# A change to a kernel

A Trainium2 kernel in raw Bass. Each change is traced through the code before it is run; then its result is given, and at the end why.

## The inputs

From the reference program:

~~~python
kernel_name = 'mk_xattn_ffn_d2_seqx_r8_4cc5ed'
~~~

The reference program's inputs, by name, type and shape:

~~~text
x: float32 [32, 128, 128]
ctx_1024: float32 [32, 128, 128]
mask_BxSxS2_ik1: int32 [32, 128, 128]
L0_xattn_Wq: float32 [128, 128]
L0_xattn_Wk: float32 [128, 128]
L0_xattn_Wv: float32 [128, 128]
L0_xattn_Wo: float32 [128, 128]
L0_ffn_W1: float32 [512, 128]
L0_ffn_b1: float32 [512]
L0_ffn_W2: float32 [128, 512]
L0_ffn_b2: float32 [128]
L1_xattn_Wq: float32 [128, 128]
L1_xattn_bq: float32 [128]
L1_xattn_Wk: float32 [32, 128]
L1_xattn_bk: float32 [32]
L1_xattn_Wv: float32 [32, 128]
L1_xattn_bv: float32 [32]
L1_xattn_Wo: float32 [128, 128]
L1_xattn_bo: float32 [128]
L1_xattn_ln_g: float32 [128]
L1_xattn_ln_b: float32 [128]
L1_ffn_wg_red: float32 [16, 128]
L1_ffn_wg: float32 [8, 16]
L1_ffn_w1: float32 [8, 128, 512]
L1_ffn_b1: float32 [8, 512]
L1_ffn_w2: float32 [8, 512, 128]
L1_ffn_b2: float32 [8, 128]
~~~

## The kernel

This version passes the check below. Parts that the changes do not touch are left out, as marked.

~~~python
from contextlib import ExitStack
import numpy as np
import concourse.bass as bass
from concourse import mybir
ALU = mybir.AluOpType
ACT = mybir.ActivationFunctionType
AX = mybir.AxisListType
F32 = mybir.dt.float32
BF16 = mybir.dt.bfloat16
F16 = mybir.dt.float16
I32 = mybir.dt.int32
B, S, D = 32, 128, 128
HEADS, DK = 16, 8
KV1 = 4
FF = 512
FC = FF // 128
EXPERTS, GATE = 8, 16
QUARTERS = 4
HQ = HEADS // QUARTERS
PAIR = 2 * S
# ... lines 21 to 26 left out
TERMS = 96
ROWS = TERMS + 3
VW = DK + 1
VP = 3 * VW
# ... lines 31 to 36 stand in the diff
    with ctx:
        def sb(name, shape, dt=F32):
            return ctx.enter_context(nc.sbuf_tensor(name, shape, dt))
        sems = {}
        def sem(name):
            if name not in sems:
                sems[name] = ctx.enter_context(nc.semaphore(name))
            return sems[name]
        def count(value):
            return max(value, 0) if isinstance(value, int) else value
        bank = [ctx.enter_context(nc.psum_tensor(f"bank{i}", [128, 512], F32)) for i in range(8)]
        SCORE = bank[0:2]
# ... lines 49 to 55 stand in the diff
        negI = sb("negI", [128, 128], BF16)
        upper = sb("upper", [128, 128], BF16)
        cosT = sb("cosT", [128, 128])
# ... lines 59 to 66 left out
        F1 = sb("F1", [128, FF])
        F1b = sb("F1b", [128, FC])
        F2 = sb("F2", [128, FC, 128])
# ... lines 70 to 76 stand in the diff
        ctxT = [sb(f"ctxT{i}", [128, PAIR]) for i in range(2)]
        adj = [sb(f"adj{i}", [128, 2, 128], I32) for i in range(2)]
        mask = sb("mask", [128, BODY, 128], BF16)
# ... lines 80 to 84 left out
        xnT = sb("xnT", [128, 512])
        rotA = [sb(f"rotA{i}", [128, PAIR]) for i in range(2)]
        rotB = [sb(f"rotB{i}", [128, PAIR]) for i in range(2)]
# ... lines 88 to 95 stand in the diff
        negmax = sb("negmax", [128, 2, HEADS])
        negrest = sb("negrest", [128, HEADS])
        negp = sb("negp", [128, 8, HEADS], BF16)
# ... lines 99 to 111 left out
        fxn = sb("fxn", [128, 2, 128])
        fxnT = sb("fxnT", [128, 2, PAIR])
        hT = sb("hT", [128, 2, FC, PAIR])
# ... lines 115 to 137 stand in the diff
            (eye[:], a["eye"]), (W0[:], a["W0"].rearrange("n e m -> e n m")),
            (cosT[:], a["cosT"]), (sinT[:], a["sinT"]),
            (eyeb[:], a["eyeb"]), (negI[:], a["negI"]), (upper[:], a["upper"]),
            (W1Q[:], a["W1Q"]), (W1K[:], a["W1K"]), (W1V[:], a["W1V"]), (W1O[:], a["W1O"]),
            (cols[:, 0:4], a["cols"]),
            (rowsb[:, 0, 0:32], a["bv"].partition_broadcast(128)),
            (rowsb[:, 1, :], a["bo"].partition_broadcast(128)),
            (rowsb[:, 2, :], a["b2"].partition_broadcast(128)),
# ... lines 146 to 152 stand in the diff
        ]
        X_CHUNKS = 4
        LOADED = 16 * len(loads)
# ... lines 156 to 166 left out
        def pair(k):
            return body["i"] * (BODY // 2) + k // 2
        def parity(k):
# ... lines 170 to 175 stand in the diff
        def _(sp):
            for c in range(X_CHUNKS):
                w = B // X_CHUNKS
                sp.dma_start(X[:, c * w:(c + 1) * w, :], xd[:, c * w:(c + 1) * w, :]).then_inc(sem("x_loaded"), 16)
                if c == 0:
                    for dst, src in loads:
                        sp.dma_start(dst, src).then_inc(sem("weights_loaded"), 16)
            def attention(L):
                n_kv = (HEADS, KV1)[L]
                def known(value):
                    return value if isinstance(value, int) else sp.snap(value)
                def load_ctx(k):
                    p, b = pair(k), parity(k)
                    before, column, row = known(p - 1), known(p * PAIR), known(p * 2)
                    sp.wait_ge(sem(f"v_projected{L}"), count(before))
                    sp.dma_start(ctxT[b][:], ctxd[:, bass.ds(column, PAIR)]).then_inc(sem(f"ctx_loaded{L}{b}"), 16)
                    if L:
                        sp.wait_ge(sem("mask_made"), count(before))
                        sp.dma_start(adj[b][:], maskd[:, bass.ds(row, 2), :]).then_inc(sem(f"adj_loaded{b}"), 16)
# ... lines 195 to 212 left out
                if L == 0:
                    sp.wait_ge(sem("stacks_cleared"), count(4))
# ... lines 215 to 217 left out
                def step(t, j):
                    if j % 2 == 0 and not (isinstance(t, int) and t + 4 >= B):
                        load_ctx(j + 4)
                    if j % 2 == 0 and not (isinstance(t, int) and (t == 0 or t + 2 >= B)):
                        stack(j + 2)
                    if not (isinstance(t, int) and t + 1 >= B):
                        max_rows(t + 1, ((j + 1) // 2) % 2, (j + 1) % 2)
# ... lines 225 to 234 stand in the diff
            def quantize_sums():
                for i in range(2):
                    pe.wait_ge(sem("abs_summed"), count(i + 1))
                    nc.tensor.matmul(MISC[i][:, 0:1], ones[:], qred[:, i:i + 1], start=True, stop=True).then_inc(sem("abs_total"), 1)
                pe.wait_ge(sem("gate_unit"), count(5))
                nc.tensor.transpose(MISC[2][0:GATE, 0:EXPERTS], wgs[:, 1, :], eye[0:EXPERTS, 0:EXPERTS]).then_inc(sem("gate_T"), 1)
# ... lines 241 to 243 left out
            def attention(L):
                n_kv = (HEADS, KV1)[L]
                WQ, WK, WV, WO = ((W0[:, 0, :], W0[:, 2, :], W0[:, 4, :], W0[:, 5, :]) if L == 0 else
                                  (W1Q[:], W1K[:], W1V[:], W1O[:]))
                def xn_transposes(p, first=False):
                    pe.wait_ge(sem(f"xn_ready{L}"), count(2 * (p + 1)))
                    pe.wait_ge(sem(f"k_bank_read{L}" if first else f"v_split{L}"), count(p if first else 3 * (p - 1)))
                    for b in range(2):
                        mm = nc.tensor.transpose(MISC[0][:, b * S:(b + 1) * S], xn[:, b, :], eye[:])
                    mm.then_inc(sem(f"xn_transposed{L}"), 1)
                def project_q(p):
                    pe.wait_ge(sem(f"xnT_ready{L}"), count(p + 1))
                    nc_ = MISC[1]
                    mm = nc.tensor.matmul(nc_[:, 0:PAIR], WQ, xnT[:, 0:PAIR], start=True, stop=True)
                    if L == 0:
                        mm = nc.tensor.matmul(nc_[:, PAIR:2 * PAIR], W0[:, 1, :], xnT[:, 0:PAIR], start=True, stop=True)
                    mm.then_inc(sem(f"q_projected{L}"), 1)
                def project_k(k):
# ... lines 262 to 264 left out
                    mm = nc.tensor.matmul(MISC[2][0:m, 0:PAIR], WK, ctxT[b][:], start=True, stop=True)
                    if L == 0:
                        mm = nc.tensor.matmul(MISC[2][:, PAIR:2 * PAIR], W0[:, 3, :], ctxT[b][:], start=True, stop=True)
                    mm.then_inc(sem(f"k_projected{L}"), 1)
                def project_v(p, b):
                    m = n_kv * DK
                    for h in range(2):
                        mm = nc.tensor.matmul(MISC[0][:, h * 128:h * 128 + m], ctxT[b][:, h * S:(h + 1) * S], WV,
                                              start=True, stop=True)
                    mm.then_inc(sem(f"v_projected{L}"), 1)
                def scores(t, c, pb, tb, mj, k):
# ... lines 276 to 286 left out
                    for i in range(HQ):
                        h = c * HQ + i
                        kv = h if L == 0 else c
                        mm = nc.tensor.matmul(o[:, i * 128:(i + 1) * 128], Qs[pb][0:TERMS, h, tb * S:(tb + 1) * S],
# ... lines 291 to 412 left out
            def ffn():
                def transposes(p, b):
                    pe.wait_ge(sem("f_xn_ready"), count(2 * (p + 1)))
                    pe.wait_ge(sem("f_xnT_ready"), count(p - 1))
                    for h in range(2):
                        mm = nc.tensor.transpose(bank[b][:, h * S:(h + 1) * S], fxn[:, h, :], eye[:])
                    mm.then_inc(sem("f_transposed"), 1)
                def up(p, b):
                    pe.wait_ge(sem("f_xnT_ready"), count(p + 1))
                    for c in range(FC):
                        pe.wait_ge(sem("f_relu"), count(FC * p + c - FC + 1))
                        nc.tensor.matmul(bank[2 + c][:, 0:PAIR], F1[:, c * 128:(c + 1) * 128], fxnT[:, b, :],
                                         start=True, stop=True).then_inc(sem("f_up"), 1)
                def down(p, b):
                    pe.wait_ge(sem("f_relu"), count(FC * (p + 1)))
                    for h in range(2):
                        pe.wait_ge(sem("f_bank_read"), count(2 * p + h - 1))
                        for c in range(FC):
                            mm = nc.tensor.matmul(bank[6 + h][:, 0:128], hT[:, b, c, h * S:(h + 1) * S], F2[:, c, :],
                                                  start=(c == 0), stop=(c == FC - 1))
                        mm.then_inc(sem("f_down"), 1)
                def step(p, b, last):
                    if last < 2:
                        transposes(p + 2, b)
                    if last < 1 or last == 2:
                        pass
                    if not last == 3:
                        up(p + 1, 1 - b)
                    down(p, b)
# ... lines 442 to 446 left out
                with pe.Fori(1, PAIRS // 2 - 1) as i:
                    for b in range(2):
                        step(i * 2 + b, b, 0)
# ... lines 450 to 495 stand in the diff
            def attention(L):
                def evac_xnT(p):
                    act.wait_ge(sem(f"xn_transposed{L}"), count(p + 1))
                    act.wait_ge(sem(f"q_projected{L}"), count(p))
                    nc.scalar.copy(xnT[:, 0:PAIR], MISC[0][:, 0:PAIR]).then_inc(sem(f"xnT_ready{L}"), 1)
# ... lines 501 to 539 left out
                def step(t, j):
                    first = isinstance(t, int) and t == 0
                    for c in range(QUARTERS):
                        exps(t, c)
                    if not first:
                        evac_out(t, j)
                    if j % 2 == 1 and L and not (isinstance(t, int) and t + 3 >= B):
                        biased(j + 3, 0)
                        biased(j + 3, 1)
                    if not (isinstance(t, int) and t + 1 >= B):
                        evac_max(t + 1, (j + 1) % 2, j % 2 == 0)
                    if j % 2 == 0 and not (isinstance(t, int) and t + 4 >= B):
                        evac_xnT(pair(j) + 2)
                body_loop(act, step)
                evac_out(B, 0)
            def ffn():
                def step(p, b):
                    act.wait_ge(sem("f_transposed"), count(p + 1))
                    act.wait_ge(sem("f_up"), count(FC * (p - 1)))
                    nc.scalar.copy(fxnT[:, b, :], bank[b][:, 0:PAIR]).then_inc(sem("f_xnT_ready"), 1)
# ... lines 560 to 571 left out
                with act.Fori(1, PAIRS // 2 - 1) as i:
                    for b in range(2):
# ... lines 574 to 610 stand in the diff
            def attention(L):
                def cut(k, which):
# ... lines 613 to 626 left out
                    nc.gpsimd.tensor_tensor(pc[0:m, 1, :], f, h, ALU.subtract).then_inc(sem(f"{nm}_pieces{L}"), 1)
                    pool.wait_ge(sem(f"{nm}_pieces{L}"), 5 * p + 3)
                    nc.gpsimd.tensor_tensor(r, f, h, ALU.subtract).then_inc(sem(f"{nm}_pieces{L}"), 1)
                    pool.wait_ge(sem(f"{nm}_pieces{L}"), 5 * p + 4)
                    nc.gpsimd.tensor_tensor(pc[0:m, 2, :], r, pc[0:m, 1, :], ALU.subtract).then_inc(sem(f"{nm}_pieces{L}"), 1)
                def low(t, c):
                    pool.wait_ge(sem(f"exp_done{L}"), count(2 * (4 * t + c + 1)))
                    pool.wait_ge(sem(f"pv_done{L}"), count(4 * t + c - 3))
                    nc.gpsimd.tensor_tensor(Pl[:, c, :], P32[:, c, :], Ph[:, c, :], ALU.subtract).then_inc(sem(f"low_even{L}"), 1)
                if L == 0:
# ... lines 637 to 643 stand in the diff
                    cut(2 * p, 1)
                def step(t, j):
                    low(t, 0)
                    if L and not (isinstance(t, int) and t == 0):
                        out_rstd(t)
                    if j % 2 == 0 and not (isinstance(t, int) and t + 4 >= B):
                        rstd_of(f"xn_ready{L}", pair(j) + 2, 2, mv, rstd)
                    if j % 2 == 0 and not (isinstance(t, int) and (t == 0 or t + 2 >= B)):
                        cut(j + 2, 1)
                    low(t, 2)
                    if j % 2 == 1 and not (isinstance(t, int) and t + 3 >= B):
                        cut(j + 3, 0)
                def out_rstd(t):
                    pool.wait_ge(sem("out_norm1"), count(4 * t))
                    pool.wait_ge(sem("out_centred"), count(t - 1))
                    nc.gpsimd.tensor_tensor(orstd[:], omv[:, 1:2], powers[:, 5:6], ALU.add).then_inc(sem("out_rstd"), 1)
# ... lines 660 to 665 left out
            rstd_of("f_xn_ready", 0, 2, mv, rstd)
            with pool.Fori(1, PAIRS) as p:
# ... lines 668 to 674 stand in the diff
                for i in range(n):
                    nc.vector.bn_stats(st_[:, i, :], src(i)).then_inc(sem(name + "_stats"), 1)
                dve.wait_ge(sem(name + "_stats"), index * 2 * n + n)
                dve.sem_inc(sem("stats_seen"), 1)
                for i in range(n):
                    nc.vector.bn_aggr(mv_[:, i, :], st_[:, i, :]).then_inc(sem(name + "_stats"), 1)
            def norm_apply(name, index, n, src, mv_, rs_, dst):
                dve.wait_ge(sem(name + "_rstd"), count(2 * (index + 1)))
                for i in range(n):
# ... lines 684 to 691 stand in the diff
            for i in range(2):
                nc.vector.memset(Ks[i][TERMS:ROWS, :, :], 1.0).then_inc(sem("stacks_cleared"), 1)
# ... lines 694 to 700 stand in the diff
            for i, w in enumerate(FW):
                dve.wait_ge(sem("abs_total"), count(i + 1))
                nc.vector.tensor_scalar(qgam[:, i:i + 1], MISC[i][:, 0:1], 1.0 / (FF * D), 1e-5, ALU.mult, ALU.add).then_inc(sem(f"quant{i}"), 1)
                dve.wait_ge(sem(f"quant{i}"), 1)
                nc.vector.reciprocal(qred[:, i:i + 1], qgam[:, i:i + 1]).then_inc(sem(f"quant{i}"), 1)
                dve.wait_ge(sem(f"quant{i}"), 2)
                nc.vector.tensor_scalar(w, w, qred[:, i:i + 1], 1.0, ALU.mult, ALU.min).then_inc(sem(f"quant{i}"), 1)
                dve.wait_ge(sem(f"quant{i}"), 3)
                nc.vector.tensor_scalar(w, w, -1.0, BIG_ROUND, ALU.max, ALU.add).then_inc(sem(f"quant{i}"), 1)
# ... lines 710 to 724 left out
            def attention(L):
# ... lines 726 to 840 left out
                def step(t, j):
                    first = isinstance(t, int) and t == 0
                    ahead = not (isinstance(t, int) and t + 1 >= B)
# ... lines 844 to 883 left out
            def ffn():
# ... lines 885 to 890 left out
                def add(p):
                    for h in range(2):
                        dve.wait_ge(sem("f_down"), count(2 * p + h + 1))
                        x = X[:, p * 2 + h, :] if isinstance(p, int) else X[:, bass.ds(p * 2 + h, 1), :].rearrange("p o d -> p (o d)")
                        nc.vector.tensor_tensor(tmp[:, h, :], bank[6 + h][:, 0:128], rowsb[:, 2, :], ALU.add).then_inc(sem("f_bank_read"), 1)
                        dve.wait_ge(sem("f_bank_read"), 2 * p + h + 1)
                        nc.vector.tensor_tensor(x, x, tmp[:, h, :], ALU.add).then_inc(sem("f_added"), 1)
# ... lines 898 to 901 left out
                with dve.Fori(0, PAIRS - 3) as p:
                    norm(p + 3)
                    add(p)
# ... lines 905 to 955 stand in the diff
    c, s = np.cos(f).astype(np.float32), np.sin(f).astype(np.float32)
    cosT = np.zeros((DK, HEADS, S), np.float32)
# ... lines 958 to 965 left out
def kernel(**inputs):
# ... lines 967 to 970 left out
    order = by_component(HEADS)
# ... lines 972 to 980 left out
    arrays = {
# ... lines 982 to 987 left out
        "W1Q": g["L1_xattn_Wq"][order].T, "W1K": g["L1_xattn_Wk"][order1].T, "W1V": g["L1_xattn_Wv"].T, "W1O": g["L1_xattn_Wo"].T,
        "cols": cols, "bv": g["L1_xattn_bv"], "bo": g["L1_xattn_bo"], "b2": g["L0_ffn_b2"],
# ... lines 990 to 1004 stand in the diff
~~~

## The check

Each version is built for the chip and then run in the instruction-level simulator with its race detector on. The run must end, and the outputs must be finite and agree with the reference within bounds. A version can fail by a data race, a semaphore race, a deadlock, NaN or inf, wrong values, a read of memory that it has not written, or a refusal by the build. The simulator fills memory that was never written with NaN and refuses most reads of bytes that still belong to an earlier tile. The race detector takes semaphore waits and drains, with what follows from them, as order. Queue order serves between TensorE's matmuls and transposes, except in the row-tile case below; on another engine it does not order a compute instruction's write after an earlier compute instruction's read, whatever the distance. It also counts as data races, when nothing orders them, two engines on one PSUM bank and 32-partition quadrant, reads included; two matmuls from different row tiles of one tiling mode into one bank and quadrant; and two Pool instructions in which different Q7 cores both read or both write the same 16 partitions, the cores being counted from each operand's start partition. A wait on an engine's compute instruction covers its earlier compute instructions. Most reads of SBUF or PSUM bytes last written under another tensor's name are refused, padding included.

## Change 1, to the kernel above

~~~diff
--- before.py
+++ after.py
@@ -31,6 +31,11 @@
 SCALE = float(1.0 / np.sqrt(np.float32(DK)))
 MASKED = -float(2.0 ** 100)
 LN_EPS = 1e-5
+RW = 2 * D + 4
+SCORE_AT, TOKEN_AT = 2 * D, 2 * D + 1
+TOKENS = B * S
+BLOCKS = B + EXPERTS - 1
+TURNS = 3
 BIG_ROUND = 12582912.0
 def build(nc, a, out):
     ctx = ExitStack()
@@ -49,7 +54,8 @@
         SCORET = bank[2:4]
         PVOUT = bank[4]
         MISC = bank[5:8]
-        X = sb("X", [128, B, D])
+        XR = sb("XR", [128, B, RW])
+        X = XR[:, :, D:2 * D]
         eye = sb("eye", [128, 128])
         eyeb = sb("eyeb", [128, 128], BF16)
         ones = sb("ones", [128, 128])
@@ -70,7 +76,6 @@
         WG = sb("WG", [128, GATE])
         wgr = sb("wgr", [EXPERTS, GATE])
         M1 = sb("M1", [128, EXPERTS, FF])
-        M1b = sb("M1b", [128, EXPERTS, FC])
         M2 = sb("M2", [128, EXPERTS, FC, 128])
         M2b = sb("M2b", [128, EXPERTS, 128])
         rank = sb("rank", [128, EXPERTS])
@@ -88,8 +93,8 @@
         full = [sb(f"full{i}", [128, PAIR]) for i in range(2)]
         rest = [sb(f"rest{i}", [128, PAIR]) for i in range(2)]
         piece = [sb(f"piece{i}", [128, 3, PAIR], BF16) for i in range(2)]
-        Qs = [sb(f"Qs{i}", [ROWS, HEADS, PAIR], BF16) for i in range(2)]
-        Ks = [sb(f"Ks{i}", [ROWS, HEADS, PAIR], BF16) for i in range(2)]
+        Qs = [sb(f"Qs{i}", [128, HEADS, PAIR], BF16) for i in range(2)]
+        Ks = [sb(f"Ks{i}", [128, HEADS, PAIR], BF16) for i in range(2)]
         vfull = sb("vfull", [128, 2, 128])
         vrest = sb("vrest", [128, 2, 128])
         Vp = sb("Vp", [128, BODY, HEADS, 3, VW], BF16)
@@ -115,23 +120,45 @@
         tmp = sb("tmp", [128, 2, 128])
         qred = sb("qred", [128, 2])
         qgam = sb("qgam", [128, 2])
-        mxn = sb("mxn", [128, 4, 128])
-        mhT = sb("mhT", [128, 2, FC, 512])
-        my = sb("my", [128, 2, 128])
-        macc = sb("macc", [128, 4, 128])
-        xrT = sb("xrT", [GATE, 512])
+        def carve(tile, *widths):
+            flat = tile[:].rearrange("p h s -> p (h s)").bitcast(F32)
+            ends_ = np.cumsum(widths)
+            assert ends_[-1] <= flat.shape[1]
+            return [flat[:, int(e - w):int(e)] for e, w in zip(ends_, widths)]
+        *bh0, mxT0 = carve(Qs[0], FF, FF, FF, 512)
+        *bh, mxT1 = carve(Qs[1], FF, FF, FF, 512)
+        *bhT, by0 = carve(Ks[0], FF, FF, FF, D)
+        views = carve(Ks[1], *[D] * TURNS, *[RW - D] * TURNS, *[128] * TURNS, *[D] * TURNS)
+        XA, XB, bxT, by = (views[i * TURNS:(i + 1) * TURNS] for i in range(4))
+        mxT = [mxT0, mxT1]
+        xrT = [sb(f"xrT{i}", [GATE, 512]) for i in range(2)]
         wgT = sb("wgT", [GATE, EXPERTS])
         wgn = sb("wgn", [EXPERTS, 3])
         wgs = sb("wgs", [EXPERTS, 2, GATE])
-        lg = sb("lg", [128, 4, EXPERTS])
-        gtmp = sb("gtmp", [128, 4, EXPERTS])
-        gs = sb("gs", [128, 4, 4])
-        wt = sb("wt", [128, 4, EXPERTS])
-        mst = sb("mst", [128, 4, 6])
-        mmv = sb("mmv", [128, 4, 2])
-        mrs = sb("mrs", [128, 4])
+        mst = [sb(f"mst{i}", [128, 4, 6]) for i in range(2)]
+        mmv = [sb(f"mmv{i}", [128, 4, 2]) for i in range(2)]
+        mrs = [sb(f"mrs{i}", [128, 4]) for i in range(2)]
+        lg = sb("lg", [128, B, EXPERTS])
+        ex = sb("ex", [128, B, EXPERTS])
+        cand = sb("cand", [128, B, EXPERTS])
+        chosen = sb("chosen", [128, B, EXPERTS], BF16)
+        top = sb("top", [128, 3, B])
+        cnt = sb("cnt", [128, EXPERTS, B])
+        cum = sb("cum", [128, EXPERTS, B])
+        place = sb("place", [128, 2, EXPERTS * B])
+        zero = sb("zero", [128, EXPERTS * B])
+        ends = sb("ends", [128, 4, EXPERTS + 1])
+        slot = sb("slot", [128, B])
+        sloti = sb("sloti", [128, B], I32)
+        blk = sb("blk", [1, BLOCKS])
+        blkge = sb("blkge", [1, BLOCKS, EXPERTS - 1])
+        expf = sb("expf", [1, BLOCKS])
+        expert = sb("expert", [1, BLOCKS], I32)
+        before = sb("before", [128, 128], BF16)
+        onesb = sb("onesb", [128, 128], BF16)
+        M1b = sb("M1b", [128, EXPERTS, FF])
+        rows_d = nc.dram_tensor("expert_rows", [BLOCKS * 128, RW], F32, kind="Internal").ap()
         xd = a["x"].rearrange("b s d -> s b d")
-        od = out.rearrange("b s d -> s b d")
         maskd = a["mask"].rearrange("b q k -> q b k")
         ctxd = a["ctxT"]
         loads = [
@@ -146,7 +173,8 @@
             (F1[:], a["F1"]), (F1b[:], a["F1b"]), (F2[:], a["F2"].rearrange("(c p) n -> p c n", p=128)),
             (WG[:], a["WG"]), (wgr[:], a["wg"]),
             (rank[:], a["rank"].partition_broadcast(128)),
-            (M1b[:], a["M1b"]),
+            (M1b[:].rearrange("p e n -> p (e n)"), a["M1b"].rearrange("e n -> (e n)").partition_broadcast(128)),
+            (before[:], a["before"]), (blk[:], a["blk"].rearrange("(o n) -> o n", o=1)),
             (M2b[:], a["M2b"].rearrange("e n -> (e n)").partition_broadcast(128)),
             (M1[:], a["M1"].rearrange("e p n -> p e n")),
             (M2[:], a["M2"].rearrange("e (c p) n -> p e c n", p=128)),
@@ -170,6 +198,14 @@
             return k // 2 % 2
         def turns(k):
             return body["i"] + k // 4 + 1
+        def block_loop(eng, step, first, end):
+            for j in range(first, 2 * TURNS):
+                step(j, j % TURNS, j // TURNS + 1)
+            with eng.Fori(2, BLOCKS // TURNS - 1) as i:
+                for r in range(TURNS):
+                    step(i * TURNS + r, r, i + 1)
+            for j in range(BLOCKS - TURNS, end):
+                step(j, j % TURNS, j // TURNS + 1)
         body["i"] = 0
         block = ctx.enter_context(nc.Block())
         @block.sync
@@ -224,11 +260,26 @@
                         max_rows(t + 1, ((j + 1) // 2) % 2, (j + 1) % 2)
                 body_loop(sp, step)
             attention(0)
+            sp.wait_ge(sem("zeros_set"), 1)
+            sp.dma_start(rows_d.rearrange("(n p) w -> p n w", p=128)[:, :, 0:2 * D],
+                         zero[:].unsqueeze(1).broadcast_to([128, BLOCKS, 2 * D])).then_inc(sem("rows_blank"), 16)
+            sp.dma_start(rows_d[:, 2 * D:RW], a["tails"]).then_inc(sem("rows_blank"), 16)
             attention(1)
-            for g in range(B // 4):
-                sp.wait_ge(sem("out_ready"), count(g + 1))
-                sp.dma_start(od[:, 4 * g:4 * g + 4, :], X[:, 4 * g:4 * g + 4, :]).then_inc(sem("stored"), 16)
-            sp.wait_ge(sem("stored"), 16 * (B // 4))
+            def load_xn(j, r):
+                ahead = j - TURNS + 1
+                sp.wait_ge(sem("b_transposed"), count(ahead))
+                sp.dma_start(XA[r], rows_d[bass.ds(j * 128, 128), 0:D]).then_inc(sem(f"xa_loaded{r}"), 16)
+            def load_x(j, r, turn):
+                sp.wait_ge(sem(f"gone_out{r}"), count(16 * (turn - 1)))
+                sp.dma_start(XB[r], rows_d[bass.ds(j * 128, 128), D:RW]).then_inc(sem(f"xb_loaded{r}"), 16)
+            sp.wait_ge(sem("scattered"), 16 * B)
+            for j in range(TURNS):
+                load_xn(j, j)
+            def step(j, r, turn):
+                if not isinstance(j, int) or j + TURNS < BLOCKS:
+                    load_xn(j + TURNS, r)
+                load_x(j, r, turn)
+            block_loop(sp, step, 0, BLOCKS)
         @block.tensor
         def _(pe):
             pe.wait_ge(sem("weights_loaded"), LOADED)
@@ -450,46 +501,72 @@
                 step(PAIRS - 2, 0, 2)
                 step(PAIRS - 1, 1, 3)
                 pe.wait_ge(sem("f_bank_read"), count(2 * PAIRS))
-            def moe():
-                for g in range(B // 4):
-                    pe.wait_ge(sem("m_xn_ready"), count(4 * (g + 1)))
-                    pe.wait_ge(sem("m_gated"), count(0))
-                    if g:
-                        pe.wait_ge(sem("m_acc"), count(64 * g))
+            def gate():
+                G = B // 4
+                def transposes(g):
+                    pe.wait_ge(sem("m_xn_ready"), 4 * (g + 1))
+                    pe.wait_ge(sem("m_xT_ready"), count(g - 1))
                     for h in range(4):
-                        mm = nc.tensor.transpose(bank[0][:, h * S:(h + 1) * S], mxn[:, h, :], eye[:])
+                        mm = nc.tensor.transpose(bank[g % 2][:, h * S:(h + 1) * S], XR[:, 4 * g + h, 0:D], eye[:])
                     mm.then_inc(sem("m_transposed"), 1)
-                    pe.wait_ge(sem("m_xnT"), count(g + 1))
-                    nc.tensor.matmul(bank[1][0:GATE, :], WG[:], xnT[:], start=True, stop=True).then_inc(sem("m_red"), 1)
-                    pe.wait_ge(sem("m_redT"), count(g + 1))
+                def reduced(g):
+                    pe.wait_ge(sem("m_xT_ready"), g + 1)
+                    pe.wait_ge(sem("m_reduced_read"), count(g - 1))
+                    nc.tensor.matmul(bank[2 + g % 2][0:GATE, :], WG[:], mxT[g % 2], start=True, stop=True
+                                     ).then_inc(sem("m_reduced"), 1)
+                def logits(g):
+                    pe.wait_ge(sem("m_reduced_read"), g + 1)
+                    pe.wait_ge(sem("m_logits_read"), count(g - 1))
                     for h in range(4):
-                        mm = nc.tensor.matmul(bank[0][:, h * EXPERTS:(h + 1) * EXPERTS], xrT[:, h * S:(h + 1) * S], wgT[:],
-                                              start=True, stop=True)
+                        mm = nc.tensor.matmul(bank[4 + g % 2][:, h * EXPERTS:(h + 1) * EXPERTS],
+                                              xrT[g % 2][:, h * S:(h + 1) * S], wgT[:], start=True, stop=True)
                     mm.then_inc(sem("m_logits"), 1)
-                    def up(e):
-                        n = g * EXPERTS + e
+                for g in range(G + 2):
+                    if g < G:
+                        transposes(g)
+                    if 1 <= g <= G:
+                        reduced(g - 1)
+                    if g >= 2:
+                        logits(g - 2)
+                pe.wait_ge(sem("chosen_ready"), 1)
+                oh = chosen[:].rearrange("p t e -> p (t e)")
+                nc.tensor.matmul(bank[6][:, 0:B * EXPERTS], before[:], oh, start=True, stop=True).then_inc(sem("ranked"), 1)
+                nc.tensor.matmul(bank[7][:, 0:B * EXPERTS], onesb[:], oh, start=True, stop=True).then_inc(sem("ranked"), 1)
+            def experts():
+                def step(j, r, turn):
+                    n1, n2, p1 = (r + 1) % TURNS, (r + 2) % TURNS, (r - 1) % TURNS
+                    if not isinstance(j, int) or j + 2 < BLOCKS:
+                        pe.wait_ge(sem(f"xa_loaded{n2}"), 16 * (turn + (r + 2) // TURNS))
+                        pe.wait_ge(sem("b_xT_ready"), count(j + 2))
+                        nc.tensor.transpose(bank[0][:, 0:128], XA[n2], eye[:]).then_inc(sem("b_transposed"), 1)
+                    if not isinstance(j, int) or 0 <= j + 1 < BLOCKS:
+                        e = pe.value_load(expert[0:1, bass.ds(j + 1, 1)], min_val=0, max_val=EXPERTS - 1)
+                        pe.wait_ge(sem("b_xT_ready"), count(j + 2))
+                        pe.wait_ge(sem("b_biased"), count(j - 1))
+                        nc.tensor.matmul(bank[1 + n1][:], bxT[n1], M1[:, bass.ds(e, 1), :].rearrange("p o n -> p (o n)"),
+                                         start=True, stop=True).then_inc(sem("b_up"), 1)
+                    if not isinstance(j, int) or 0 <= j < BLOCKS:
+                        pe.wait_ge(sem("b_gelu"), count(j + 1))
+                        pe.wait_ge(sem("b_hT_ready"), count(j - 2))
                         for c in range(FC):
-                            pe.wait_ge(sem("m_gelu"), count(FC * n + c - 3))
-                            nc.tensor.matmul(bank[2 + c][:], M1[:, e, c * 128:(c + 1) * 128], xnT[:],
-                                             start=True, stop=True).then_inc(sem("m_up"), 1)
-                    def down(e):
-                        n = g * EXPERTS + e
-                        pe.wait_ge(sem("m_gelu"), count(FC * (n + 1)))
-                        for h in range(4):
-                            pe.wait_ge(sem("m_bank_read"), count(4 * n + h - 1))
-                            for c in range(FC):
-                                mm = nc.tensor.matmul(bank[6 + h % 2][:, 0:128], mhT[:, e % 2, c, h * S:(h + 1) * S],
-                                                      M2[:, e, c, :], start=(c == 0), stop=(c == FC - 1))
-                            mm.then_inc(sem("m_down"), 1)
-                    up(0)
-                    for e in range(EXPERTS):
-                        if e + 1 < EXPERTS:
-                            up(e + 1)
-                        down(e)
+                            mm = nc.tensor.transpose(bank[4 + r][:, c * 128:(c + 1) * 128], bh[r][:, c * 128:(c + 1) * 128], eye[:])
+                        mm.then_inc(sem("b_h_transposed"), 1)
+                    if not isinstance(j, int) or 0 <= j - 1 < BLOCKS:
+                        e = pe.value_load(expert[0:1, bass.ds(j - 1, 1)], min_val=0, max_val=EXPERTS - 1)
+                        pe.wait_ge(sem("b_hT_ready"), count(j))
+                        pe.wait_ge(sem("b_y_read"), count(j - 1))
+                        for c in range(FC):
+                            mm = nc.tensor.matmul(bank[7][:, 0:D], bhT[p1][:, c * 128:(c + 1) * 128],
+                                                  M2[:, bass.ds(e, 1), c, :].rearrange("p o n -> p (o n)"),
+                                                  start=(c == 0), stop=(c == FC - 1))
+                        mm.then_inc(sem("b_down"), 1)
+                pe.wait_ge(sem("expert_ready"), 1)
+                block_loop(pe, step, -2, BLOCKS + 1)
             attention(0)
             ffn()
             attention(1)
-            moe()
+            gate()
+            experts()
         @block.scalar
         def _(act):
             act.wait_ge(sem("weights_loaded"), LOADED)
@@ -574,37 +651,52 @@
                         step(i * 2 + b + 2, b)
                         relus(i * 2 + b + 1, 1 - b)
                 relus(PAIRS - 1, 1)
-            def moe():
-                for g in range(B // 4):
-                    act.wait_ge(sem("m_transposed"), count(g + 1))
-                    act.wait_ge(sem("m_up"), count(FC * EXPERTS * g))
-                    nc.scalar.copy(xnT[:], bank[0][:]).then_inc(sem("m_xnT"), 1)
-                    act.wait_ge(sem("m_red"), count(g + 1))
-                    nc.scalar.copy(xrT[:], bank[1][0:GATE, :]).then_inc(sem("m_redT"), 1)
-                    act.wait_ge(sem("m_maxed"), count(g + 1))
-                    for h in range(4):
-                        nc.scalar.activation(gtmp[:, h, :], lg[:, h, :], ACT.Exp, bias=gs[:, h, 0:1],
-                                             accum_out=gs[:, h, 1:2]).then_inc(sem("m_exp"), 1)
-                    for e in range(EXPERTS):
-                        n = g * EXPERTS + e
-                        for c in range(FC):
-                            act.wait_ge(sem("m_up"), count(FC * n + c + 1))
-                            act.wait_ge(sem("m_down"), count(4 * (n - 1)))
-                            nc.scalar.activation(mhT[:, e % 2, c, :], bank[2 + c][:], ACT.Gelu, bias=M1b[:, e, c:c + 1]
-                                                 ).then_inc(sem("m_gelu"), 1)
+            def gate():
+                G = B // 4
+                for g in range(G + 1):
+                    if g < G:
+                        act.wait_ge(sem("m_transposed"), g + 1)
+                        act.wait_ge(sem("m_reduced"), count(g - 1))
+                        nc.scalar.copy(mxT[g % 2], bank[g % 2][:]).then_inc(sem("m_xT_ready"), 1)
+                    if g >= 1:
+                        act.wait_ge(sem("m_reduced"), g)
+                        act.wait_ge(sem("m_logits"), count(g - 2))
+                        nc.scalar.copy(xrT[(g - 1) % 2][:], bank[2 + (g - 1) % 2][0:GATE, :]).then_inc(sem("m_reduced_read"), 1)
+                act.wait_ge(sem("logits_centred"), 1)
+                nc.scalar.activation(ex[:], lg[:], ACT.Exp).then_inc(sem("gate_exp"), 1)
+            def experts():
+                def step(j, r, turn):
+                    n1, n2 = (r + 1) % TURNS, (r + 2) % TURNS
+                    if not isinstance(j, int) or j + 2 < BLOCKS:
+                        act.wait_ge(sem("b_transposed"), count(j + 3))
+                        act.wait_ge(sem("b_up"), count(j))
+                        nc.scalar.copy(bxT[n2], bank[0][:, 0:128]).then_inc(sem("b_xT_ready"), 1)
+                    if not isinstance(j, int) or 0 <= j + 1 < BLOCKS:
+                        act.wait_ge(sem("b_biased"), count(j + 2))
+                        act.wait_ge(sem("b_h_transposed"), count(j - 1))
+                        nc.scalar.activation(bh[n1], bh0[n1], ACT.Gelu).then_inc(sem("b_gelu"), 1)
+                    if not isinstance(j, int) or 0 <= j < BLOCKS:
+                        act.wait_ge(sem("b_h_transposed"), count(j + 1))
+                        act.wait_ge(sem("b_down"), count(j - 2))
+                        nc.scalar.copy(bhT[r], bank[4 + r][:]).then_inc(sem("b_hT_ready"), 1)
+                block_loop(act, step, -2, BLOCKS)
             attention(0)
             ffn()
             attention(1)
-            moe()
+            gate()
+            experts()
         @block.gpsimd
         def _(pool):
             nc.gpsimd.memset(powers[:, 0:4], -0.5).then_inc(sem("powers_set"), 1)
             nc.gpsimd.memset(powers[:, 4:5], 0.5).then_inc(sem("powers_set"), 1)
             nc.gpsimd.memset(powers[:, 5:9], LN_EPS).then_inc(sem("powers_set"), 1)
             pool.wait_ge(sem("powers_set"), 3)
+            pool.wait_ge(sem("tails_cleared"), 1)
+            nc.gpsimd.iota(XR[:].bitcast(I32)[:, :, TOKEN_AT:TOKEN_AT + 1].rearrange("p t o -> p (t o)"), pattern=[[S, B]], base=0,
+                           channel_multiplier=1).then_inc(sem("tokens_numbered"), 1)
             def rstd_of(name, index, n, mv_, rs_):
                 pool.wait_ge(sem(name + "_stats"), count(2 * n * (index + 1)))
-                pool.wait_ge(sem(name), count(n * index))
+                pool.wait_ge(sem(name), count(n * (index if n == 2 else index - 1)))
                 nc.gpsimd.tensor_tensor(rs_[:], mv_[:, :, 1:2].rearrange("p n o -> p (n o)"), powers[:, 5:5 + n], ALU.add).then_inc(sem(name + "_rstd"), 1)
                 pool.wait_ge(sem(name + "_rstd"), 2 * index + 1)
                 nc.gpsimd.tensor_tensor(rs_[:], rs_[:], powers[:, 0:n], ALU.pow).then_inc(sem(name + "_rstd"), 1)
@@ -637,7 +729,7 @@
                     pool.wait_ge(sem("gate_unit"), count(2))
                     nc.gpsimd.tensor_tensor(wgn[:, 1:2], wgn[:, 0:1], powers[0:EXPERTS, 4:5], ALU.pow).then_inc(sem("gate_norm"), 1)
                     for i in range(2):
-                        nc.gpsimd.memset(Qs[i][:], 0.0).then_inc(sem("stacks_cleared"), 1)
+                        nc.gpsimd.memset(Qs[i][0:ROWS], 0.0).then_inc(sem("stacks_cleared"), 1)
                 for p in range(2):
                     rstd_of(f"xn_ready{L}", p, 2, mv, rstd)
                     cut(2 * p, 0)
@@ -668,7 +760,22 @@
                 rstd_of("f_xn_ready", p, 2, mv, rstd)
             attention(1)
             for g in range(B // 4):
-                rstd_of("m_xn_ready", g, 4, mmv, mrs)
+                rstd_of("m_xn_ready", g, 4, mmv[g % 2], mrs[g % 2])
+            pool.wait_ge(sem("rows_blank"), 32)
+            pool.wait_ge(sem("slots_ready"), 1)
+            pool.wait_ge(sem("tokens_numbered"), 1)
+            for t in range(B):
+                nc.gpsimd.indirect_dma_start(out=rows_d, out_offset=bass.IndirectOffsetOnAxis(ap=sloti[:, t:t + 1], axis=0),
+                                             in_=XR[:, t, :], in_offset=None).then_inc(sem("scattered"), 16)
+            def step(j, r, turn):
+                pool.wait_ge(sem("b_y_ready"), count(j + 1))
+                pool.sem_inc(sem("going_out"), 1)
+                at_ = XB[r].bitcast(I32)[:, TOKEN_AT - D:TOKEN_AT - D + 1]
+                nc.gpsimd.indirect_dma_start(out=out, out_offset=bass.IndirectOffsetOnAxis(ap=at_, axis=0),
+                                             in_=by[r], in_offset=None).then_inc(sem(f"gone_out{r}"), 16)
+            block_loop(pool, step, 0, BLOCKS)
+            for r in range(TURNS):
+                pool.wait_ge(sem(f"gone_out{r}"), 16 * (BLOCKS // TURNS))
         @block.vector
         def _(dve):
             def norm_stats(name, index, n, src, st_, mv_):
@@ -684,8 +791,12 @@
                     nc.vector.tensor_scalar(dst(i), src(i), mv_[:, i, 0:1], rs_[:, i:i + 1], ALU.subtract, ALU.mult
                                             ).then_inc(sem(name), 1)
             for i in range(2):
-                nc.vector.memset(Ks[i][:], 0.0).then_inc(sem("k_cleared"), 1)
+                nc.vector.memset(Ks[i][0:ROWS], 0.0).then_inc(sem("k_cleared"), 1)
             nc.vector.memset(ones[:], 1.0).then_inc(sem("ones_set"), 1)
+            nc.vector.memset(onesb[:], 1.0).then_inc(sem("ones_set"), 1)
+            nc.vector.memset(zero[:], 0.0).then_inc(sem("zeros_set"), 1)
+            nc.vector.memset(ends[:], 0.0).then_inc(sem("ones_set"), 1)
+            nc.vector.memset(XR[:, :, SCORE_AT:RW], 0.0).then_inc(sem("tails_cleared"), 1)
             nc.vector.memset(Vp[:], 0.0).then_inc(sem("v_cleared"), 1)
             nc.vector.memset(negp[:], 0.0).then_inc(sem("ones_set"), 1)
             dve.wait_ge(sem("k_cleared"), 2)
@@ -694,7 +805,8 @@
             dve.wait_ge(sem("v_cleared"), 1)
             nc.vector.memset(Vp[:, :, :, 0, DK:VW], 1.0).then_inc(sem("v_cleared"), 1)
             dve.wait_ge(sem("weights_loaded"), LOADED)
-            dve.wait_ge(sem("ones_set"), 2)
+            dve.wait_ge(sem("ones_set"), 4)
+            dve.wait_ge(sem("zeros_set"), 1)
             FW = (F1[:], F2[:].rearrange("p c n -> p (c n)"))
             for i, w in enumerate(FW):
                 nc.vector.tensor_reduce(qred[:, i:i + 1], w, AX.X, ALU.add, apply_absolute_value=True).then_inc(sem("abs_summed"), 1)
@@ -905,51 +1017,108 @@
                 for p in range(PAIRS - 3, PAIRS):
                     add(p)
                 dve.wait_ge(sem("f_added"), 2 * PAIRS)
-            def moe():
+            def gate():
+                G = B // 4
                 dve.wait_ge(sem("attn_added1"), 2 * B)
-                for g in range(B // 4):
-                    dve.wait_ge(sem("m_transposed"), count(g))
-                    norm_stats("m_xn_ready", g, 4, lambda i: X[:, 4 * g + i, :], mst, mmv)
-                    norm_apply("m_xn_ready", g, 4, lambda i: X[:, 4 * g + i, :], mmv, mrs, lambda i: mxn[:, i, :])
-                    dve.wait_ge(sem("m_logits"), count(g + 1))
-                    nc.vector.tensor_copy(lg[:], bank[0][:, 0:4 * EXPERTS].rearrange("p (h e) -> p h e", h=4)).then_inc(sem("m_gate"), 1)
-                    dve.wait_ge(sem("m_gate"), 8 * g + 1)
-                    nc.vector.tensor_reduce(gs[:, :, 0:1], lg[:], AX.X, ALU.max, negate=True).then_inc(sem("m_maxed"), 1)
-                    dve.wait_ge(sem("m_maxed"), count(g + 1))
-                    dve.wait_ge(sem("m_exp"), count(4 * (g + 1)))
-                    nc.vector.reciprocal(gs[:, :, 2:3], gs[:, :, 1:2]).then_inc(sem("m_gate"), 1)
-                    dve.wait_ge(sem("m_gate"), 8 * g + 2)
-                    nc.vector.tensor_scalar(gs[:, :, 3:4], gs[:, :, 0:1], -1.0, None, ALU.mult).then_inc(sem("m_gate"), 1)
-                    dve.wait_ge(sem("m_gate"), 8 * g + 3)
-                    nc.vector.tensor_tensor(wt[:], lg[:], gs[:, :, 3:4].broadcast_to([128, 4, EXPERTS]), ALU.is_ge).then_inc(sem("m_gate"), 1)
-                    dve.wait_ge(sem("m_gate"), 8 * g + 4)
-                    nc.vector.tensor_tensor(wt[:], wt[:], rank[:].unsqueeze(1).broadcast_to([128, 4, EXPERTS]), ALU.mult).then_inc(sem("m_gate"), 1)
-                    dve.wait_ge(sem("m_gate"), 8 * g + 5)
-                    nc.vector.tensor_reduce(gs[:, :, 3:4], wt[:], AX.X, ALU.max).then_inc(sem("m_gate"), 1)
-                    dve.wait_ge(sem("m_gate"), 8 * g + 6)
-                    nc.vector.tensor_tensor(wt[:], rank[:].unsqueeze(1).broadcast_to([128, 4, EXPERTS]),
-                                                   gs[:, :, 3:4].broadcast_to([128, 4, EXPERTS]), ALU.is_equal).then_inc(sem("m_gate"), 1)
-                    dve.wait_ge(sem("m_gate"), 8 * g + 7)
-                    nc.vector.tensor_tensor(wt[:], wt[:], gs[:, :, 2:3].broadcast_to([128, 4, EXPERTS]), ALU.mult).then_inc(sem("m_gate"), 1)
-                    dve.wait_ge(sem("m_gate"), 8 * (g + 1))
-                    for e in range(EXPERTS):
-                        for h in range(4):
-                            n = (g * EXPERTS + e) * 4 + h
-                            dve.wait_ge(sem("m_down"), count(n + 1))
-                            nc.vector.tensor_tensor(my[:, h % 2, :], bank[6 + h % 2][:, 0:128], M2b[:, e, :], ALU.add).then_inc(sem("m_bank_read"), 1)
-                            dve.wait_ge(sem("m_bank_read"), n + 1)
-                            dve.wait_ge(sem("m_acc"), count(2 * (n - 3) - 64 * 0 if n >= 4 else 0))
-                            if e == 0:
-                                nc.vector.tensor_scalar(macc[:, h, :], my[:, h % 2, :], wt[:, h, e:e + 1], None, ALU.mult).then_inc(sem("m_acc"), 2)
-                            else:
-                                nc.vector.scalar_tensor_tensor(macc[:, h, :], my[:, h % 2, :], wt[:, h, e:e + 1], macc[:, h, :],
-                                                               ALU.mult, ALU.add).then_inc(sem("m_acc"), 2)
-                    dve.wait_ge(sem("m_acc"), 64 * (g + 1))
-                    nc.vector.tensor_tensor(X[:, 4 * g:4 * g + 4, :], X[:, 4 * g:4 * g + 4, :], macc[:], ALU.add).then_inc(sem("out_ready"), 1)
+                for g in range(G + 3):
+                    if g < G:
+                        norm_stats("m_xn_ready", g, 4, lambda i: X[:, 4 * g + i, :], mst[g % 2], mmv[g % 2])
+                    if 1 <= g <= G:
+                        norm_apply("m_xn_ready", g - 1, 4, lambda i: X[:, 4 * (g - 1) + i, :], mmv[(g - 1) % 2], mrs[(g - 1) % 2],
+                                   lambda i: XR[:, 4 * (g - 1) + i, 0:D])
+                    if g >= 3:
+                        k = g - 3
+                        dve.wait_ge(sem("m_logits"), k + 1)
+                        nc.vector.tensor_copy(lg[:, 4 * k:4 * k + 4, :], bank[4 + k % 2][:, 0:4 * EXPERTS].rearrange("p (h e) -> p h e", h=4)
+                                              ).then_inc(sem("m_logits_read"), 1)
+                dve.wait_ge(sem("m_logits_read"), G)
+                per = [128, B, EXPERTS]
+                ranks = rank[:].unsqueeze(1).broadcast_to(per)
+                def col(i):
+                    return top[:, i, :].unsqueeze(2).broadcast_to(per)
+                nc.vector.tensor_reduce(top[:, 0, :], lg[:], AX.X, ALU.max, negate=True).then_inc(sem("choosing"), 1)
+                dve.wait_ge(sem("choosing"), 1)
+                nc.vector.tensor_tensor(lg[:], lg[:], col(0), ALU.add).then_inc(sem("logits_centred"), 1)
+                dve.wait_ge(sem("logits_centred"), 1)
+                nc.vector.scalar_tensor_tensor(cand[:], lg[:], 0.0, ranks, ALU.is_ge, ALU.mult).then_inc(sem("choosing"), 1)
+                dve.wait_ge(sem("choosing"), 2)
+                nc.vector.tensor_reduce(top[:, 1, :], cand[:], AX.X, ALU.max).then_inc(sem("choosing"), 1)
+                dve.wait_ge(sem("choosing"), 3)
+                nc.vector.tensor_tensor(chosen[:], ranks, col(1), ALU.is_equal).then_inc(sem("chosen_ready"), 1)
+                dve.wait_ge(sem("gate_exp"), 1)
+                nc.vector.tensor_reduce(top[:, 2, :], ex[:], AX.X, ALU.add).then_inc(sem("choosing"), 1)
+                dve.wait_ge(sem("choosing"), 4)
+                dve.wait_ge(sem("tokens_numbered"), 1)
+                nc.vector.reciprocal(XR[:, :, SCORE_AT], top[:, 2, :]).then_inc(sem("choosing"), 1)
+                dve.wait_ge(sem("ranked"), 2)
+                nc.vector.tensor_copy(cnt[:], bank[7][:, 0:B * EXPERTS].rearrange("p (t e) -> p e t", e=EXPERTS)).then_inc(sem("placing"), 1)
+                dve.wait_ge(sem("placing"), 1)
+                cumf, cntf = cum[:].rearrange("p e t -> p (e t)"), cnt[:].rearrange("p e t -> p (e t)")
+                nc.vector.tensor_tensor_scan(cumf, cntf, zero[:], 0.0, ALU.add, ALU.add).then_inc(sem("placing"), 1)
+                dve.wait_ge(sem("placing"), 2)
+                nc.vector.tensor_copy(ends[:, 0, 1:EXPERTS + 1], cum[:, :, B - 1]).then_inc(sem("placing"), 1)
+                nc.vector.tensor_tensor(place[:, 0, :], cumf, cntf, ALU.subtract).then_inc(sem("placing"), 1)
+                dve.wait_ge(sem("placing"), 4)
+                n = ends[:, 1, 0:EXPERTS]
+                nc.vector.tensor_tensor(n, ends[:, 0, 1:EXPERTS + 1], ends[:, 0, 0:EXPERTS], ALU.subtract).then_inc(sem("placing"), 1)
+                dve.wait_ge(sem("placing"), 5)
+                nc.vector.tensor_scalar(n, n, 63.5, 1.0 / 128, ALU.add, ALU.mult).then_inc(sem("placing"), 1)
+                dve.wait_ge(sem("placing"), 6)
+                nc.vector.tensor_scalar(n, n, BIG_ROUND, None, ALU.add).then_inc(sem("placing"), 1)
+                dve.wait_ge(sem("placing"), 7)
+                nc.vector.tensor_scalar(n, n, BIG_ROUND, None, ALU.subtract).then_inc(sem("placing"), 1)
+                dve.wait_ge(sem("placing"), 8)
+                nc.vector.tensor_tensor_scan(ends[:, 2, 1:EXPERTS + 1], n, zero[:, 0:EXPERTS], 0.0, ALU.add, ALU.add).then_inc(sem("placing"), 1)
+                dve.wait_ge(sem("placing"), 9)
+                nc.vector.scalar_tensor_tensor(ends[:, 3, 0:EXPERTS], ends[:, 2, 0:EXPERTS], 128.0, ends[:, 0, 0:EXPERTS],
+                                               ALU.mult, ALU.subtract).then_inc(sem("placing"), 1)
+                nc.vector.tensor_tensor(blkge[:], blk[:].unsqueeze(2).broadcast_to([1, BLOCKS, EXPERTS - 1]),
+                                        ends[0:1, 2, 1:EXPERTS].unsqueeze(1).broadcast_to([1, BLOCKS, EXPERTS - 1]),
+                                        ALU.is_ge).then_inc(sem("placing"), 1)
+                dve.wait_ge(sem("placing"), 11)
+                nc.vector.tensor_reduce(expf[:], blkge[:], AX.X, ALU.add).then_inc(sem("placing"), 1)
+                p0 = place[:, 0, :].rearrange("p (e t) -> p e t", t=B)
+                p1 = place[:, 1, :].rearrange("p (e t) -> p e t", t=B)
+                nc.vector.tensor_tensor(p1, p0, ends[:, 3, 0:EXPERTS].unsqueeze(2).broadcast_to([128, EXPERTS, B]), ALU.add
+                                        ).then_inc(sem("placing"), 1)
+                dve.wait_ge(sem("placing"), 13)
+                nc.vector.tensor_copy(expert[:], expf[:]).then_inc(sem("expert_ready"), 1)
+                nc.vector.tensor_tensor(cand[:], bank[6][:, 0:B * EXPERTS].rearrange("p (t e) -> p t e", e=EXPERTS),
+                                        p1.rearrange("p e t -> p t e"), ALU.add).then_inc(sem("placing"), 1)
+                dve.wait_ge(sem("placing"), 14)
+                nc.vector.tensor_tensor(cand[:], cand[:], chosen[:], ALU.mult).then_inc(sem("placing"), 1)
+                dve.wait_ge(sem("placing"), 15)
+                nc.vector.tensor_reduce(slot[:], cand[:], AX.X, ALU.add).then_inc(sem("placing"), 1)
+                dve.wait_ge(sem("placing"), 16)
+                nc.vector.tensor_copy(sloti[:], slot[:]).then_inc(sem("slots_ready"), 1)
+            def experts():
+                def step(j, r, turn):
+                    n1, p1 = (r + 1) % TURNS, (r - 1) % TURNS
+                    if not isinstance(j, int) or 0 <= j + 1 < BLOCKS:
+                        e = dve.value_load(expert[0:1, bass.ds(j + 1, 1)], min_val=0, max_val=EXPERTS - 1)
+                        dve.wait_ge(sem("b_up"), count(j + 2))
+                        dve.wait_ge(sem("b_gelu"), count(j - 1))
+                        nc.vector.tensor_tensor(bh0[n1], bank[1 + n1][:], M1b[:, bass.ds(e, 1), :].rearrange("p o n -> p (o n)"), ALU.add
+                                                ).then_inc(sem("b_biased"), 1)
+                    if not isinstance(j, int) or 0 <= j - 1 < BLOCKS:
+                        e = dve.value_load(expert[0:1, bass.ds(j - 1, 1)], min_val=0, max_val=EXPERTS - 1)
+                        prior = turn - 1 if r == 0 else turn
+                        dve.wait_ge(sem("b_down"), count(j))
+                        dve.wait_ge(sem("b_y_ready"), count(j - 1))
+                        nc.vector.tensor_tensor(by0, bank[7][:, 0:D], M2b[:, bass.ds(e, 1), :].rearrange("p o n -> p (o n)"), ALU.add
+                                                ).then_inc(sem("b_y_read"), 1)
+                        dve.wait_ge(sem("b_y_read"), count(j))
+                        dve.wait_ge(sem(f"xb_loaded{p1}"), 16 * prior)
+                        dve.wait_ge(sem(f"gone_out{p1}"), count(16 * (prior - 1)))
+                        nc.vector.scalar_tensor_tensor(by[p1], by0, XB[p1][:, SCORE_AT - D:SCORE_AT - D + 1], XB[p1][:, 0:D],
+                                                       ALU.mult, ALU.add).then_inc(sem("b_y_ready"), 1)
+                dve.wait_ge(sem("expert_ready"), 1)
+                block_loop(dve, step, -1, BLOCKS + 1)
             attention(0)
             ffn()
             attention(1)
-            moe()
+            gate()
+            experts()
 def rope_tables():
     inv = (1.0 / np.power(np.float32(10000.0), np.arange(0, DK, 2, dtype=np.float32) / np.float32(DK))).astype(np.float32)
     f = np.outer(np.arange(S, dtype=np.float32), inv).astype(np.float32)
@@ -990,15 +1159,20 @@
         "F1": g["L0_ffn_W1"].T, "F1b": g["L0_ffn_b1"].reshape(FC, 128).T, "F2": g["L0_ffn_W2"].T,
         "WG": g["L1_ffn_wg_red"].T, "wg": g["L1_ffn_wg"],
         "rank": (EXPERTS - np.arange(EXPERTS)).astype(np.float32),
-        "M1": g["L1_ffn_w1"], "M1b": g["L1_ffn_b1"].reshape(EXPERTS, FC, 128).transpose(2, 0, 1), "M2": g["L1_ffn_w2"], "M2b": g["L1_ffn_b2"],
+        "M1": g["L1_ffn_w1"], "M1b": g["L1_ffn_b1"], "M2": g["L1_ffn_w2"], "M2b": g["L1_ffn_b2"],
     }
+    tails = np.zeros((BLOCKS * 128, RW - 2 * D), np.float32)
+    tails[:, TOKEN_AT - 2 * D] = (TOKENS + np.arange(BLOCKS * 128, dtype=np.int32)).view(np.float32)
+    arrays["tails"] = tails
+    arrays["before"] = np.triu(np.ones((128, 128)), 1).astype(ml_dtypes.bfloat16)
+    arrays["blk"] = np.arange(BLOCKS, dtype=np.float32)
     nc = bacc.Bacc("TRN2", target_bir_lowering=False, num_devices=1)
     feeds, aps = {}, {}
     for name, v in arrays.items():
         v = np.ascontiguousarray(v)
         feeds[f"in_{name}"] = v
         aps[name] = nc.dram_tensor(f"in_{name}", v.shape, mybir.dt.from_np(v.dtype), kind="ExternalInput").ap()
-    out = nc.dram_tensor("out_0", (B, S, D), F32, kind="ExternalOutput").ap()
+    out = nc.dram_tensor("out_0", (TOKENS + BLOCKS * 128, D), F32, kind="ExternalOutput").ap()
     build(nc, aps, out)
     r = run_bass_kernel_spmd(nc, [feeds], core_ids=[0])
-    return r.results[0]["out_0"]
+    return r.results[0]["out_0"][0:TOKENS].reshape(B, S, D)
~~~

### Trace

1. The hunks, in order.
- Constants: RW = 260, SCORE_AT = 256, TOKEN_AT = 257, BLOCKS = 39, TURNS = 3.
- `X` becomes a view of `XR` [128, 32, 260].
- `M1b` moves and grows to [128, 8, 512].
- `Qs` and `Ks` get 128 partitions.
- `carve` makes fp32 views of `Qs` and `Ks`; routing tiles and the DRAM tensor `rows_d` are new.
- The loads gain `before` and `blk`; `LOADED` follows `len(loads)`.
- `block_loop` is new.
- SP: blanks `rows_d`, loads `XA` and `XB`; the old store goes.
- PE: `gate` uses banks 0 to 7; `experts` uses bank 0, 1-3, 4-6 and 7.
- ACT: copies, Exp, Gelu.
- Pool: iota, a changed `rstd_of` wait, memset to `ROWS`, two indirect scatters.
- DVE: memsets, routing arithmetic, bias and scale.
- Host: `tails`, `before`, `blk`, a longer `out`.

2. Space and shapes. In bytes per partition, `XR` adds 16896, `M1b` adds 16256, the second `xrT` 2048, `lg`, `ex`, `cand`, `cnt`, `cum` and `zero` 1024 each, `place` 2048, and small tiles about 4000. That is about 47 KiB. Removed are `mxn` 2048, `mhT` 16384, `my` 1024 and `macc` 2048, about 21.5 KiB with the small tiles. Net growth is near 26 KiB. The total cannot be formed, because many allocations are left out. Each carved tile holds 16 × 256 bf16 = 2048 fp32. The widths are 2048, 2048, 1664 and 384 + 396 + 384 + 384 = 1548, so the assert holds. The views keep the tensor names `Qs` and `Ks`, and each is written whole before it is read.

3. `block_loop`. The first part ends at j = 5, `Fori(2, 12)` gives j = 6 to 35, and the tail starts at 36. No block is missed. For j = -2, r = 1 and turn = 0, so n2 = 0 and the wait is `xa_loaded0` ≥ 16 × (0 + 1), the first load. For j = -1, n2 = 1 and the wait is 16. For j = 0, n2 = 2 and the wait is 16 × 1. For j = 36, n2 = 2 and turn = 13, so 208, the thirteenth load of slot 2 (block 38). In the loop the largest j + 3 is 38, in range.

4. Expert pipeline hazards.
- `load_xn(j)` waits `b_transposed` ≥ j − 2, so block j − 3 has left `XA[r]`.
- The transpose of block j + 2 waits `b_xT_ready` ≥ j + 2: bank 0 was copied for block j + 1.
- Up of block j + 1 waits `b_biased` ≥ j − 1, which frees the bank of block j − 2.
- The ACT write of `bxT[n2]` waits `b_up` ≥ j, which covers block j − 1, the last reader.
- `bh0`, `bh`, `bhT` and bank 4 + r each wait for the block three back by the same arithmetic.
- Down of block j − 1 waits `b_y_read` ≥ j − 1, which frees bank 7.
- `load_x` waits `gone_out{r}`. That scatter followed `b_y_ready`, so DVE's read of `XB[r]` is over.
- For `prior`: j = 1 gives block 0 and 16; j = 3 gives block 2 and 16; j = 39 gives 13 × 16.

Can the per-slot DMA semaphores be ambiguous? Each slot has one DMA in flight, since the next load waits on the consumer of the last. `scattered` is waited at its full 512 and `rows_blank` at 32. A deadlock through SP does not form: step j needs the transpose of block j and the scatter of block j − 3, and neither needs a later SP step.

5. Gate banks against expert banks. PE's `expert_ready` wait covers DVE's earlier read of bank 7 into `cnt`. The read of bank 6 into `cand` is issued after the `expert_ready` copy. The first PE write of bank 6 in `experts` is block 2, behind `xa_loaded`, `scattered` and `slots_ready`, which follows that read. Closed.

6. Gate pipeline on DVE and Pool. `norm_stats(g)` writes `mmv[g % 2]`, last read by `norm_apply(g − 2)` on DVE. The DVE order is stats 0, stats 1, apply 0, stats 2, apply 1. Is `bn_aggr` of stats 2 ordered after apply 0? It waits on `_stats` ≥ 20, raised by the `bn_stats` of group 2, which are issued after apply 0. A wait on an engine's compute instruction covers its earlier compute instructions, so it is closed. Pool's read of `mmv[0]` for group 0 is covered by apply 0's wait on `_rstd` ≥ 2. The write of `mst[0]` comes after the same chain. Pool's write of `mrs[g % 2]` waits `m_xn_ready` ≥ 4(g − 1), that is apply g − 2. The opening line of `norm_stats` is left out.

7. Semaphore ambiguity on `_stats`. Pool waits 8(g + 1), all from DVE in one order, so the value is unique. `placing` and `choosing` have DVE as their only producer. The counts run 1, 2, 4, 5 to 9, 11, 13, 14, 15, 16 and match the waits. `ones_set` has four increments and is waited at 4.

8. The score column. `reciprocal(XR[:, :, SCORE_AT], ...)` raises `choosing` to 5 and no line waits for 5. Does the Pool scatter read it unordered? `slots_ready` comes from a later DVE instruction, which covers it. The iota is ordered by `tails_cleared` and `tokens_numbered`.

9. Reuse of `cand`. The write after `placing` ≥ 13 follows the reduce covered by `choosing` ≥ 3. The multiply reads `chosen` after many later waits. In-place `lg` is read by ACT after `logits_centred`.

10. Carved views against attention. `mxT` overlays `Qs`. ACT writes it after `m_transposed`, which follows `m_xn_ready` and `attn_added1` ≥ 64, so the reads of layer 1 are finished by that chain. `XA` and `XB` come after `scattered`. The first transposes into banks 0 and 1 lie behind the same wait. The removed `stored` wait is replaced by the final `gone_out` waits at 16 × 13.

11. Routing values. The block count is round((n + 63.5)/128): n = 0 gives 0.496 → 0, n = 1 → 1, n = 128 gives 1.496 → 1, n = 129 → 2. That is the ceiling. The sum is at most 39. `before` with ones above the diagonal counts earlier partitions. The slot is rank + (cum − cnt) − tokens of earlier experts + 128 × earlier blocks, so slots are unique and below 4992. The iota gives t × 128 + p, the row b × S + s. Padding rows target 4096 + row, inside `out`. Counts up to 128 accumulate in fp32 PSUM. Token numbers travel only by DMA, so their bits stay intact. `rows_d` is fully written: 256 columns of zeros and 4 of tails.

12. Legality. Pool touches no PSUM, and each DVE instruction has at most one PSUM input. The indirect DMAs are on GpSimd with unique indices. `by0`, `XB` and `by` all start at partition 0. The `tails` DMA moves 4992 runs of 16 bytes, far below the descriptor limit. The Trainium skill does not say whether `value_load` or a register-offset moving operand is accepted.

13. Weighing. No printed line leads to a race, a hang or a wrong index. The open risks are the 26 KiB of SBUF growth and the builder's treatment of the dynamic operands, neither decidable here. The riskiest new access is PE's write of bank 6 for block 2 against DVE's late read into `cand`; `sp.wait_ge(sem("scattered"), 16 * B)`, behind `slots_ready`, closes it. The forecast is a pass.

Verdict before the run: it passes the check (chance of passing: 57 in 100).

### Result

The version passed the check.

## Why change 1 passed

A near version failed with a data race:

~~~text
RaceCondition: Single-core race (core 0)
WRITE(out_0) without proper synchronization with prior op WRITE(out_0) that updates gone_out1 to 112, but this WRITE only waited on gone_out1 >= 96. Both are SDMA packets (numbered per (queue, engine) ring, over the whole run, in the order their producers registered them): prior is packet #51 on SWDGE queue 0 (qPoolDynamic) engine 8; current is packet #53 on SWDGE queue 0 (qPoolDynamic) engine 8: same ring (engine 8), but no packet from #51 up to (not including) #53 carries DMB or WB, and a bit on the later packet itself orders nothing before it. Remedy: DMB or WB on the earlier packet (or one [cut]
[cut]
~~~

From that version to this one (the hunks that bear on the fault; 6 others are left out):

~~~diff
--- before.py
+++ after.py
@@ -218,7 +217,4 @@
                     for dst, src in loads:
                         sp.dma_start(dst, src).then_inc(sem("weights_loaded"), 16)
-            sp.wait_ge(sem("weights_loaded"), LOADED)
-            sp.dma_start(rows_d.rearrange("(n p) w -> p n w", p=128), pad[:].unsqueeze(1).broadcast_to([128, BLOCKS, RW])
-                         ).then_inc(sem("rows_blank"), 16)
             def attention(L):
                 n_kv = (HEADS, KV1)[L]
@@ -265,4 +261,8 @@
                 body_loop(sp, step)
             attention(0)
+            sp.wait_ge(sem("zeros_set"), 1)
+            sp.dma_start(rows_d.rearrange("(n p) w -> p n w", p=128)[:, :, 0:2 * D],
+                         zero[:].unsqueeze(1).broadcast_to([128, BLOCKS, 2 * D])).then_inc(sem("rows_blank"), 16)
+            sp.dma_start(rows_d[:, 2 * D:RW], a["tails"]).then_inc(sem("rows_blank"), 16)
             attention(1)
             def load_xn(j, r):
@@ -1160,7 +1162,7 @@
         "M1": g["L1_ffn_w1"], "M1b": g["L1_ffn_b1"], "M2": g["L1_ffn_w2"], "M2b": g["L1_ffn_b2"],
     }
-    padrow = np.zeros((128, RW), np.float32)
-    padrow[:, TOKEN_AT] = (TOKENS + np.arange(128, dtype=np.int32)).view(np.float32)
-    arrays["pad"] = padrow
+    tails = np.zeros((BLOCKS * 128, RW - 2 * D), np.float32)
+    tails[:, TOKEN_AT - 2 * D] = (TOKENS + np.arange(BLOCKS * 128, dtype=np.int32)).view(np.float32)
+    arrays["tails"] = tails
     arrays["before"] = np.triu(np.ones((128, 128)), 1).astype(ml_dtypes.bfloat16)
     arrays["blk"] = np.arange(BLOCKS, dtype=np.float32)
@@ -1171,5 +1173,5 @@
         feeds[f"in_{name}"] = v
         aps[name] = nc.dram_tensor(f"in_{name}", v.shape, mybir.dt.from_np(v.dtype), kind="ExternalInput").ap()
-    out = nc.dram_tensor("out_0", (TOKENS + 128, D), F32, kind="ExternalOutput").ap()
+    out = nc.dram_tensor("out_0", (TOKENS + BLOCKS * 128, D), F32, kind="ExternalOutput").ap()
     build(nc, aps, out)
     r = run_bass_kernel_spmd(nc, [feeds], core_ids=[0])
~~~

The weakest place is the Pool scatter into `out`. Three slots can be in flight, and `gone_out{r}` holds a scatter only behind the block three back. The Trainium skill ("DMA: Bandwidth & Descriptors") states that DMAs are ordered only by a wait on the completion semaphore; a shared engine or queue does not order them. The message agrees. Overlapping scatters must therefore name different rows.

Real tokens have one row each. Padding rows get theirs from `TOKENS + np.arange(BLOCKS * 128, dtype=np.int32)`, loaded by `sp.dma_start(rows_d[:, 2 * D:RW], a["tails"])`, with `out_0` sized `TOKENS + BLOCKS * 128`. That gives 4992 private targets, 4096 to 9087.

The near version broadcast one `pad` with `TOKENS + np.arange(128, dtype=np.int32)` over all blocks, so padding at partition p of any block wrote row 4096 + p. `gone_out1` reaching 112 is the seventh scatter of slot 1, block 19. DVE waits 96 before block 19's `by` and 112 only before block 22's, so the scatters of blocks 20 and 21 know just 96; the later write is likely one of them. The passing version keeps those waits and removes the shared rows. A chip run: not run.

The trace in hindsight. Step 11 holds the deciding fact, "Padding rows target 4096 + row", but tests it only for bounds. No step asks whether overlapping scatters write the same row of `out`, and step 13 ranks bank 6 as the riskiest access instead.

Step 2 is false in its sums: "small tiles about 4000" is 3512 bytes, "about 47 KiB" is 46904 bytes or 45.8 KiB, and "near 26 KiB", repeated in step 13, is 46904 − 21952 = 24952 bytes, 24.4 KiB.

Step 6 is false in "The opening line of `norm_stats` is left out": the diff prints `def norm_stats(name, index, n, src, st_, mv_):` as context, and the kernel prints the rest of its body. Step 10 rested on left-out lines of attention. The pass settles that the SBUF space fits and that the build accepts `value_load` and the register-offset operands.

To carry over. When a change adds indirect scatters that overlap through rotating slots, list the destination row of every source row, padding included, across all blocks in flight. A row shared by two scatters needs a wait that proves the earlier one complete or an explicit GpSimd drain between them, since the same queue does not order them.
